# Token convolution, norms, two attentions, gated dense and expert feed-forward layer

A Trainium2 kernel in raw Bass, and a series of changes to it. Each change is traced through the code, then its result is given.

The kernel loops over G = 8 groups of T = 4 token tiles, and each tile holds two sequences of up to 64 slots on 128 partitions. The tensor engine does every transpose and matmul into the eight banks of `ps`. The vector and scalar engines move results out, compute norms, softmax and gated hidden units, and gpsimd computes the power-of-minus-half terms. The sync engine loads `x_in` for the next group and stores `y` for the current one. Counting semaphores order the engines, with thresholds linear in the group index `g` inside the loops, and five of them (`s_out`, `s_ss`, `s_down`, `s_hid`, `s_fd`) start at `PRIME` = 1, with every wait on them raised by the same 1.

## The inputs

The reference program's inputs, by name, type and shape:

~~~text
x: float32 [64, 125, 256]
L0_tok_conv_w: float32 [256, 256, 2]
L0_tok_conv_b: float32 [256]
L0_tok_ln_gamma: float32 [256]
L0_tok_ln_beta: float32 [256]
L0_attn_Wq: float32 [256, 256]
L0_attn_bq: float32 [256]
L0_attn_Wk: float32 [256, 256]
L0_attn_bk: float32 [256]
L0_attn_Wv: float32 [256, 256]
L0_attn_bv: float32 [256]
L0_attn_Wo: float32 [256, 256]
L0_attn_bo: float32 [256]
L0_ffn_wq: float32 [256, 256]
L0_ffn_wk: float32 [256, 256]
L0_ffn_wv: float32 [256, 256]
L0_ffn_wo: float32 [256, 256]
L0_ffn_w1: float32 [256, 1024]
L0_ffn_w2: float32 [1024, 256]
L0_ffn_w3: float32 [256, 1024]
L0_ffn_attn_norm_w: float32 [256]
L0_ffn_ff_norm_w: float32 [256]
L0_ffn_moe_norm_w: float32 [256]
L0_ffn_router_w: float32 [256, 8]
L0_ffn_ew1: float32 [8, 256, 256]
L0_ffn_ew2: float32 [8, 256, 256]
L0_ffn_ew3: float32 [8, 256, 256]
~~~

## The kernel

This version passes the check below.

~~~python
from contextlib import ExitStack
import concourse.bass as bass
from concourse import mybir
F32 = mybir.dt.float32
ACT = mybir.ActivationFunctionType
ALU = mybir.AluOpType
AX = mybir.AxisListType.X
P = 128
B, L, D = 64, 125, 256
TOK = (L + 1) // 2
SLOT = 64
T = 4
G = B // (2 * T)
C = D // P
GT = T * P
H, HD = 16, 16
VW = HD + 1
FF, E = 1024, 8
UE = E * 2
UD = FF // P
U = UE + UD
XC = 2 * D // P
EPS = 1e-5
NEG = -1e30
QSCALE = HD ** -0.5
ATT, DENSE, MOE = range(3)
DOWNS = E + UD
PRIME = 1
LINKS = 61
CONV_B, GAMMA, BETA, BV, BO, W_ATT, W_FF, W_MOE = range(8)
BQ, BK, MEVEN, MODD = 0, 2, 4, 5
def program(nc, x, rows, cols, ident_in, mask_in, lower_in, conv_w, attn_w, w1_in, w3_in, w2_in, router_in,
            ew1_in, ew3_in, ew2_in, out):
    ctx = ExitStack()
    with ctx:
        def sb(name, shape):
            return ctx.enter_context(nc.sbuf_tensor(name, shape, F32))
        def sem(name):
            return ctx.enter_context(nc.semaphore(name))
        convw = sb("convw", [P, XC, D])
        attnw = sb("attnw", [P, 8, C, D])
        w1 = sb("w1", [P, C, FF])
        w3 = sb("w3", [P, C, FF])
        w2 = sb("w2", [P, UD, D])
        ew1 = sb("ew1", [P, E, C, D])
        ew3 = sb("ew3", [P, E, C, D])
        ew2 = sb("ew2", [P, E, C, D])
        router = sb("router", [P, C, E])
        rowv = sb("rowv", [P, 8, D])
        colv = sb("colv", [P, 6])
        bqs = sb("bqs", [P, C])
        ident = sb("ident", [P, P])
        mask = sb("mask", [P, SLOT])
        lower = sb("lower", [P, E * E])
        x_in = sb("x_in", [P, T, 2 * D])
        xT = sb("xT", [P, XC, GT])
        h = sb("h", [P, T, D])
        n = sb("n", [P, T, D])
        hd = sb("hd", [P, T, D])
        nT = sb("nT", [P, C, GT])
        hdT = xT[:, 0:C, :]
        qT = sb("qT", [P, C, GT])
        kT = sb("kT", [P, C, 2, GT])
        v = sb("v", [P, T, H, VW])
        scores = sb("scores", [P, 2, H, SLOT])
        probs = sb("probs", [P, 2, H, 2 * SLOT])
        pT = sb("pT", [P, 2, T * P])
        o = sb("o", [P, T, D])
        oT = sb("oT", [P, C, GT])
        gate = sb("gate", [P, 2, GT])
        up = sb("up", [P, 2, GT])
        hidT = scores[:, :, :, :].rearrange("p a h k -> p (a h k)").rearrange("p (u r) -> p u r", u=4)
        moe = sb("moe", [P, T, D])
        y = sb("y", [P, T, D])
        def squares(j):
            return xT[:, C + j // 2, D * (j % 2):D * (j % 2) + D]
        bst = sb("bst", [P, T, 6])
        mv = sb("mv", [P, T, 2])
        vare = sb("vare", [P, T])
        rstd = sb("rstd", [P, T])
        fence = sb("fence", [P, 1])
        nhalf = sb("nhalf", [P, T])
        epsv = sb("epsv", [P, T])
        ss = sb("ss", [P, 3, T])
        msq = sb("msq", [P, 3, T])
        rms = sb("rms", [P, 3, T])
        mx = sb("mx", [P, H])
        rinv = sb("rinv", [P, H])
        lg = sb("lg", [P, T, E])
        pr = sb("pr", [P, T, E])
        rs = sb("rs", [P, T])
        gt = sb("gt", [P, T * E, E])
        eq = sb("eq", [P, T * E, E])
        rank = sb("rank", [P, T, E])
        cw = sb("cw", [P, T, E])
        ps = ctx.enter_context(nc.psum_tensor("ps", [P, 8, 512], F32))
        s_w = [sem(f"s_w{i}") for i in range(4)]
        s_x = sem("s_x")
        s_setup = sem("s_setup")
        s_pad = sem("s_pad")
        s_const = sem("s_const")
        s_fold = sem("s_fold")
        s_xt_ps = sem("s_xt_ps")
        s_xt_a = sem("s_xt_a")
        s_xt_v = sem("s_xt_v")
        s_conv = sem("s_conv")
        s_order = sem("s_order")
        s_var = sem("s_var")
        s_vare = sem("s_vare")
        s_rstd = sem("s_rstd")
        s_hn = sem("s_hn")
        s_n = sem("s_n")
        s_hbo = sem("s_hbo")
        s_nT_ps = sem("s_nT_ps")
        s_nT_a = sem("s_nT_a")
        s_nT_v = sem("s_nT_v")
        s_qk_ps = sem("s_qk_ps")
        s_q = sem("s_q")
        s_k = sem("s_k")
        s_v_ps = sem("s_v_ps")
        s_v0 = sem("s_v0")
        s_v1 = sem("s_v1")
        s_s_ps = sem("s_s_ps")
        s_s_read = sem("s_s_read")
        s_s_sub = sem("s_s_sub")
        s_p = sem("s_p")
        s_pT_ps = sem("s_pT_ps")
        s_pT_a = sem("s_pT_a")
        s_pT_v = sem("s_pT_v")
        s_pv = sem("s_pv")
        s_o = sem("s_o")
        s_oT_ps = sem("s_oT_ps")
        s_oT_a = sem("s_oT_a")
        s_oT_v = sem("s_oT_v")
        s_wo = sem("s_wo")
        s_h2 = sem("s_h2")
        s_ss = sem("s_ss")
        s_msq = sem("s_msq")
        s_rms = sem("s_rms")
        s_hd = sem("s_hd")
        s_lg_ps = sem("s_lg_ps")
        s_lgs = sem("s_lgs")
        s_lge = sem("s_lge")
        s_hdT_ps = sem("s_hdT_ps")
        s_hdT_a = sem("s_hdT_a")
        s_hdT_v = sem("s_hdT_v")
        s_up_ps = sem("s_up_ps")
        s_gate = sem("s_gate")
        s_hid = sem("s_hid")
        s_down = sem("s_down")
        s_moe = sem("s_moe")
        s_fd = sem("s_fd")
        s_y = sem("s_y")
        s_out = sem("s_out")
        block = ctx.enter_context(nc.Block())
        def head(r, c, e):
            return 8 * c + 2 * r + e
        @block.sync
        def _(sp):
            def load_x(g):
                for s in range(2):
                    src = x[g, :, s]
                    sp.dma_start(x_in[SLOT * s:SLOT * s + TOK - 1, :, :],
                                 src[:, 0:L - 1, :].rearrange("j (t k) i -> t j (k i)", k=2)).then_inc(s_x, 16)
                    sp.dma_start(x_in[SLOT * s + TOK - 1:SLOT * s + TOK, :, 0:D],
                                 src[:, L - 1:L, :].rearrange("j t i -> t j i")).then_inc(s_x, 16)
            def store_y(g):
                for s in range(2):
                    sp.dma_start(out[g, :, s].rearrange("j t i -> t j i"),
                                 y[SLOT * s:SLOT * s + TOK, :, :]).then_inc(s_out, 16)
            sp.dma_start(ident[:], ident_in).then_inc(s_w[0], 16)
            sp.dma_start(mask[:], mask_in).then_inc(s_w[0], 16)
            sp.dma_start(lower[:], lower_in).then_inc(s_w[0], 16)
            sp.dma_start(colv[:], cols).then_inc(s_w[0], 16)
            sp.dma_start(rowv[:], rows).then_inc(s_w[0], 16)
            sp.wait_ge(s_pad, 2)
            load_x(0)
            sp.dma_start(convw[:], conv_w).then_inc(s_w[1], 16)
            sp.dma_start(attnw[:], attn_w).then_inc(s_w[1], 16)
            sp.dma_start(router[:], router_in).then_inc(s_w[2], 16)
            sp.dma_start(ew1[:], ew1_in).then_inc(s_w[2], 16)
            sp.dma_start(ew3[:], ew3_in).then_inc(s_w[2], 16)
            sp.dma_start(ew2[:], ew2_in).then_inc(s_w[2], 16)
            sp.dma_start(w1[:], w1_in).then_inc(s_w[3], 16)
            sp.dma_start(w3[:], w3_in).then_inc(s_w[3], 16)
            sp.dma_start(w2[:], w2_in).then_inc(s_w[3], 16)
            sp.sem_inc(s_out, PRIME)
            with sp.Fori(0, G - 1) as g:
                sp.wait_ge(s_xt_ps, g * XC + XC)
                load_x(g + 1)
                sp.wait_ge(s_y, g + 1)
                store_y(g)
            sp.wait_ge(s_y, G)
            store_y(G - 1)
            sp.wait_ge(s_out, PRIME + G * 32)
        @block.gpsimd
        def _(pool):
            pool.memset(x_in[:, 0:2, :], 0.0).then_inc(s_pad, 1)
            pool.memset(x_in[:, 2:4, :], 0.0).then_inc(s_pad, 1)
            pool.memset(nhalf[:], -0.5).then_inc(s_const, 1)
            pool.memset(epsv[:], EPS).then_inc(s_const, 1)
            pool.wait_ge(s_const, 2)
            pool.wait_ge(s_w[0], 80)
            with pool.Fori(0, G) as g:
                def power(k):
                    pool.wait_ge(s_var, g * 3 + k + 1)
                    pool.tensor_tensor(vare[:], mv[:, :, 1], epsv[:], ALU.add).then_inc(s_vare, 1)
                    pool.wait_ge(s_vare, g * 3 + k + 1)
                    pool.tensor_tensor(rstd[:], vare[:], nhalf[:], ALU.pow).then_inc(s_rstd, 1)
                def rms_power(k, at):
                    pool.wait_ge(s_ss, PRIME + g * (3 * T) + T * (k + 1))
                    pool.tensor_tensor(msq[:, at, :], ss[:, at, :], epsv[:], ALU.add).then_inc(s_msq, 1)
                    pool.wait_ge(s_msq, g * 3 + k + 1)
                    pool.tensor_tensor(rms[:, at, :], msq[:, at, :], nhalf[:], ALU.pow).then_inc(s_rms, 1)
                power(0)
                power(1)
                pool.wait_ge(s_n, g * (2 * T) + T)
                pool.tensor_tensor(h[:], h[:], rowv[:, BO:BO + 1, :].broadcast_to([P, T, D]), ALU.add).then_inc(s_hbo, 1)
                power(2)
                rms_power(0, ATT)
                rms_power(1, MOE)
                rms_power(2, DENSE)
        @block.scalar
        def _(act):
            act.wait_ge(s_w[0], 80)
            act.wait_ge(s_setup, 4)
            act.sem_inc(s_ss, PRIME)
            with act.Fori(0, G) as g:
                act.wait_ge(s_ss, PRIME + g * (3 * T))
                for c in range(0, XC, 2):
                    act.wait_ge(s_xt_ps, g * XC + c + 1)
                    act.activation(xT[:, c, :], ps[:, c, :], ACT.Copy).then_inc(s_xt_a, 1)
                for a in range(2):
                    act.wait_ge(s_nT_ps, g * 4 + 2 * a + 1)
                    act.activation(nT[:, 0, :], ps[:, 0, :], ACT.Copy).then_inc(s_nT_a, 1)
                    for c in range(C):
                        act.wait_ge(s_qk_ps, g * 8 + 4 * a + c + 1)
                        bias = bqs[:, c:c + 1] if a == 0 else 0.0
                        act.activation(qT[:, c, :], ps[:, 2 + c, :], ACT.Identity, bias=bias, scale=QSCALE).then_inc(s_q, 1)
                    if a == 1:
                        for j in range(T):
                            act.wait_ge(s_v_ps, g * 8 + 4 * a + j + 1)
                            act.activation(v[:, j, :, 0:HD], ps[:, (6 + j) % 8, 0:D].rearrange("p (h d) -> p h d", d=HD),
                                           ACT.Copy).then_inc(s_v1, 1)
                    def exps(j):
                        k = 4 * a + j
                        act.wait_ge(s_s_sub, g * 8 + k + 1)
                        if k >= 2:
                            act.wait_ge(s_pT_ps, g * 32 + 4 * (k - 1))
                        for s in range(2):
                            rows = slice(SLOT * s, SLOT * s + SLOT)
                            act.activation(probs[rows, j % 2, :, SLOT * s:SLOT * s + SLOT], scores[rows, j % 2, :, :],
                                           ACT.Exp).then_inc(s_p, 1)
                    def evac(j):
                        for q in range(4):
                            k = 4 * (4 * a + j) + q
                            act.wait_ge(s_pT_ps, g * 32 + k + 1)
                            if k >= 2:
                                act.wait_ge(s_pv, g * 32 + k - 1)
                            act.activation(pT[:, q % 2, :], ps[:, 4 + q % 2, :], ACT.Copy).then_inc(s_pT_a, 1)
                    exps(0)
                    for j in range(T):
                        if j + 1 < T:
                            exps(j + 1)
                        if a == 1 and j == 1:
                            act.wait_ge(s_lgs, g + 1)
                            act.activation(lg[:], lg[:], ACT.Exp).then_inc(s_lge, 1)
                        evac(j)
                    act.wait_ge(s_oT_ps, g * 4 + 2 * a + 1)
                    act.activation(oT[:, 0, :], ps[:, 0, :], ACT.Copy).then_inc(s_oT_a, 1)
                for j in range(T):
                    act.wait_ge(s_wo, g * 8 + T + j + 1)
                    act.activation(squares(j), ps[:, 4 + j, 0:D], ACT.Square, scale=D ** -0.5, accum_out=ss[:, ATT, j:j + 1]).then_inc(s_ss, 1)
                def gates(i):
                    act.wait_ge(s_up_ps, g * U + i + 1)
                    if i >= 2:
                        act.wait_ge(s_hid, PRIME + g * U + i - 1)
                    act.activation(gate[:, i % 2, :], ps[:, 2 * (i % 2), :], ACT.Tanh, scale=0.5).then_inc(s_gate, 1)
                for i in range(U):
                    if i == UE:
                        act.wait_ge(s_hdT_ps, g * 2 + 1)
                        act.activation(hdT[:, 0, :], ps[:, 0, :], ACT.Copy).then_inc(s_hdT_a, 1)
                    gates(i)
                    if i == UE + 1:
                        act.wait_ge(s_moe, g * E + E)
                        for j in range(T):
                            act.activation(o[:, j, :], moe[:, j, :], ACT.Square, scale=D ** -0.5, accum_out=ss[:, MOE, j:j + 1]).then_inc(s_ss, 1)
                act.wait_ge(s_down, PRIME + g * DOWNS + DOWNS)
                for j in range(T):
                    act.activation(squares(j), ps[:, 4 + j, 0:D], ACT.Square, scale=D ** -0.5, accum_out=ss[:, DENSE, j:j + 1]).then_inc(s_ss, 1)
        @block.tensor
        def _(pe):
            pe.wait_ge(s_w[0], 80)
            pe.wait_ge(s_setup, 4)
            pe.wait_ge(s_fold, 1)
            pe.wait_ge(s_w[1], 32)
            pe.wait_ge(s_w[2], 64)
            pe.wait_ge(s_w[3], 48)
            def project(dst, left, right, rows, chunks):
                for c in range(chunks):
                    mm = pe.matmul(dst, left(c), right(c), start=(c == 0), stop=(c == chunks - 1))
                return mm
            pe.sem_inc(s_down, PRIME)
            with pe.Fori(0, G) as g:
                pe.wait_ge(s_x, g * 64 + 64)
                pe.wait_ge(s_hid, PRIME + g * U)
                for c in range(XC):
                    for j in range(T):
                        mm = pe.transpose(ps[:, c, P * j:P * j + P], x_in[:, j, P * c:P * c + P], ident[:])
                    mm.then_inc(s_xt_ps, 1)
                pe.wait_ge(s_xt_a, g * 2 + 2)
                pe.wait_ge(s_xt_v, g * 2 + 2)
                pe.wait_ge(s_fd, PRIME + g * T)
                for j in range(T):
                    project(ps[:, 4 + j, 0:D], lambda c: xT[:, c, P * j:P * j + P], lambda c: convw[:, c, :], P, XC)\
                        .then_inc(s_conv, 1)
                def turn(src, bank, done):
                    for c in range(C):
                        for j in range(T):
                            mm = pe.transpose(ps[:, bank + c, P * j:P * j + P], src[:, j, P * c:P * c + P], ident[:])
                        mm.then_inc(done, 1)
                for a in range(2):
                    wq, wk, wv, wo = (attnw[:, 4 * a + i, :, :] for i in range(4))
                    pe.wait_ge(s_n, g * (2 * T) + T * (a + 1))
                    turn(n, 0, s_nT_ps)
                    pe.wait_ge(s_nT_a, g * 2 + a + 1)
                    pe.wait_ge(s_nT_v, g * 2 + a + 1)
                    for w, bank in ((wq, 2), (wk, 4)):
                        for c in range(C):
                            project(ps[:, bank + c, :], lambda k: w[:, k, P * c:P * c + P], lambda k: nT[:, k, :], P, C)\
                                .then_inc(s_qk_ps, 1)
                    for j in range(T):
                        project(ps[:, (6 + j) % 8, 0:D], lambda k: nT[:, k, P * j:P * j + P], lambda k: wv[:, k, :], P, C)\
                            .then_inc(s_v_ps, 1)
                    def score(j):
                        k = 4 * a + j
                        if j == 0:
                            pe.wait_ge(s_q, g * 4 + 2 * a + 2)
                            pe.wait_ge(s_k, g * 4 + 2 * a + 2)
                            pe.wait_ge(s_v1 if a else s_v0, g * 4 + 4)
                        else:
                            pe.wait_ge(s_s_read, g * 8 + k)
                        for r in range(4):
                            rows = slice(32 * r, 32 * r + 32)
                            for c in range(C):
                                for s in range(2):
                                    at = P * j + SLOT * s
                                    dst = ps[SLOT * s:SLOT * s + SLOT, r, 2 * SLOT * c:2 * SLOT * (c + 1)]
                                    mm = pe.matmul(dst.rearrange("p (e k) -> p e k", e=2), qT[rows, c, at:at + SLOT],
                                                   kT[rows, c, :, at:at + SLOT], start=True, stop=True)
                        mm.then_inc(s_s_ps, 1)
                    def weigh(j):
                        k = 4 * a + j
                        pe.wait_ge(s_p, g * 16 + 2 * k + 2)
                        for q in range(4):
                            if 4 * k + q >= 2:
                                pe.wait_ge(s_pT_a, g * 32 + 4 * k + q - 1)
                            for i in range(4):
                                mm = pe.transpose(ps[:, 4 + q % 2, P * i:P * i + P], probs[:, j % 2, 4 * q + i, :], ident[:])
                            mm.then_inc(s_pT_ps, 1)
                            if q >= 1:
                                values(j, q - 1)
                        values(j, 3)
                    def values(j, q):
                        k = 4 * a + j
                        pe.wait_ge(s_pT_a, g * 32 + 4 * k + q + 1)
                        if q == 0 and j >= 1:
                            pe.wait_ge(s_o, g * 8 + k)
                        for i in range(4):
                            at = head(q, i // 2, i % 2)
                            mm = pe.matmul(ps[:, 6, VW * at:VW * at + VW], pT[:, q % 2, P * i:P * i + P], v[:, j, at, :],
                                           start=True, stop=True)
                        mm.then_inc(s_pv, 1)
                    score(0)
                    if a == 1:
                        for j in range(T):
                            mm = project(ps[:, 7, E * j:E * j + E], lambda k: nT[:, k, P * j:P * j + P],
                                         lambda k: router[:, k, :], P, C)
                        mm.then_inc(s_lg_ps, 1)
                    for j in range(T):
                        if j + 1 < T:
                            score(j + 1)
                        weigh(j)
                    pe.wait_ge(s_o, g * 8 + 4 * a + 4)
                    turn(o, 0, s_oT_ps)
                    pe.wait_ge(s_oT_a, g * 2 + a + 1)
                    pe.wait_ge(s_oT_v, g * 2 + a + 1)
                    if a == 1:
                        pe.wait_ge(s_lgs, g + 1)
                    for j in range(T):
                        project(ps[:, 4 + j, 0:D], lambda k: oT[:, k, P * j:P * j + P], lambda k: wo[:, k, :], P, C)\
                            .then_inc(s_wo, 1)
                def ups(i):
                    if i >= 2:
                        pe.wait_ge(s_hid, PRIME + g * U + i - 1)
                    for which, bank in ((0, 0), (1, 1)):
                        if i < UE:
                            w = (ew1, ew3)[which][:, i // 2, :, P * (i % 2):P * (i % 2) + P]
                            src = nT
                        else:
                            w = (w1, w3)[which][:, :, P * (i - UE):P * (i - UE) + P]
                            src = hdT
                        mm = project(ps[:, 2 * (i % 2) + bank, :], lambda k: w[:, k, :], lambda k: src[:, k, :], P, C)
                    mm.then_inc(s_up_ps, 1)
                def down_expert(e):
                    pe.wait_ge(s_hid, PRIME + g * U + 2 * e + 2)
                    if e == 0:
                        pe.wait_ge(s_hd, g + 1)
                    if e >= 2:
                        pe.wait_ge(s_moe, g * E + e - 1)
                    for j in range(T):
                        mm = project(ps[:, 4 + 2 * (e % 2) + j // 2, D * (j % 2):D * (j % 2) + D],
                                     lambda k: hidT[:, (2 * e + k) % 4, P * j:P * j + P], lambda k: ew2[:, e, k, :], P, C)
                    mm.then_inc(s_down, 1)
                def down_dense(d):
                    pe.wait_ge(s_hid, PRIME + g * U + UE + d + 1)
                    if d == 0:
                        pe.wait_ge(s_moe, g * E + E)
                    for j in range(T):
                        mm = pe.matmul(ps[:, 4 + j, 0:D], hidT[:, d % 4, P * j:P * j + P], w2[:, d, :],
                                       start=(d == 0), stop=(d == UD - 1))
                    mm.then_inc(s_down, 1)
                ups(0)
                for e in range(E):
                    ups(2 * e + 1)
                    if e < E - 1:
                        ups(2 * e + 2)
                        down_expert(e)
                pe.wait_ge(s_hid, PRIME + g * U + UE - 1)
                turn(hd, 0, s_hdT_ps)
                down_expert(E - 1)
                pe.wait_ge(s_hdT_a, g + 1)
                pe.wait_ge(s_hdT_v, g + 1)
                ups(UE)
                for d in range(UD):
                    if d + 1 < UD:
                        ups(UE + d + 1)
                    down_dense(d)
        @block.vector
        def _(dve):
            order = [0]
            base = 3
            dve.memset(probs[:, 0, :, :], 0.0).then_inc(s_setup, 1)
            dve.memset(probs[:, 1, :, :], 0.0).then_inc(s_setup, 1)
            dve.memset(v[:, :, :, HD:VW], 1.0).then_inc(s_setup, 1)
            dve.wait_ge(s_w[0], 80)
            dve.tensor_scalar(bqs[:], colv[:, BQ:BQ + C], QSCALE, None, ALU.mult).then_inc(s_setup, 1)
            dve.wait_ge(s_w[1], 32)
            for c in range(XC):
                at = P * (c % 2)
                fold = dve.scalar_tensor_tensor(out=convw[:, c, at:at + P], in0=ident[:], scalar=0.5,
                                                in1=convw[:, c, at:at + P], op0=ALU.mult, op1=ALU.add)
            fold.then_inc(s_fold, 1)
            dve.sem_inc(s_hid, PRIME)
            dve.sem_inc(s_fd, PRIME)
            with dve.Fori(0, G) as g:
                def link(ins):
                    order[0] += 1
                    ins.then_inc(s_order, 1)
                    dve.wait_ge(s_order, g * LINKS + order[0])
                def layernorm(k, dst, last):
                    for j in range(T):
                        ins = dve.bn_stats(bst[:, j, :], h[:, j, :])
                    link(ins)
                    dve.memset(fence[:], 0.0)
                    for j in range(T):
                        ins = dve.bn_aggr(mv[:, j, :], bst[:, j, :])
                    ins.then_inc(s_var, 1)
                    dve.wait_ge(s_rstd, g * 3 + k + 1)
                    for j in range(T):
                        ins = dve.tensor_scalar(dst[:, j, :], h[:, j, :], mv[:, j, 0:1], rstd[:, j:j + 1],
                                                ALU.subtract, ALU.mult)
                        if last:
                            ins.then_inc(s_n, 1)
                    if not last:
                        link(ins)
                for c in range(1, XC, 2):
                    dve.wait_ge(s_xt_ps, g * XC + c + 1)
                    dve.tensor_copy(xT[:, c, :], ps[:, c, :]).then_inc(s_xt_v, 1)
                for j in range(T):
                    dve.wait_ge(s_conv, g * 4 + j + 1)
                    ins = dve.tensor_tensor(h[:, j, :], ps[:, 4 + j, 0:D], rowv[:, CONV_B, :], ALU.add)
                link(ins)
                layernorm(0, h, False)
                link(dve.tensor_tensor(h[:], h[:], rowv[:, GAMMA:GAMMA + 1, :].broadcast_to([P, T, D]), ALU.mult))
                link(dve.tensor_tensor(h[:], h[:], rowv[:, BETA:BETA + 1, :].broadcast_to([P, T, D]), ALU.add))
                layernorm(1, n, True)
                for a in range(2):
                    dve.wait_ge(s_nT_ps, g * 4 + 2 * a + 2)
                    dve.tensor_copy(nT[:, 1, :], ps[:, 1, :]).then_inc(s_nT_v, 1)
                    for c in range(C):
                        dve.wait_ge(s_qk_ps, g * 8 + 4 * a + 2 + c + 1)
                        for e in range(2):
                            m = colv[:, MEVEN + e:MEVEN + e + 1]
                            if a == 0:
                                ins = dve.tensor_scalar(kT[:, c, e, :], ps[:, 4 + c, :], colv[:, BK + c:BK + c + 1], m,
                                                        ALU.add, ALU.mult)
                            else:
                                ins = dve.tensor_scalar(kT[:, c, e, :], ps[:, 4 + c, :], m, None, ALU.mult)
                        ins.then_inc(s_k, 1)
                    if a == 0:
                        for j in range(T):
                            dve.wait_ge(s_v_ps, g * 8 + j + 1)
                            dve.tensor_tensor(v[:, j, :, 0:HD], ps[:, (6 + j) % 8, 0:D].rearrange("p (h d) -> p h d", d=HD),
                                              rowv[:, BV, :].rearrange("p (h d) -> p h d", d=HD), ALU.add).then_inc(s_v0, 1)
                    def before(j):
                        k = 4 * a + j
                        dve.wait_ge(s_s_ps, g * 8 + k + 1)
                        if k >= 2:
                            dve.wait_ge(s_p, g * 16 + 2 * (k - 1))
                        sc = scores[:, j % 2, :, :]
                        dve.tensor_tensor(sc.rearrange("p (r q) k -> p r q k", r=4),
                                          ps[:, 0:4, 0:4 * SLOT].rearrange("p r (q k) -> p r q k", q=4),
                                          mask[:, :].unsqueeze(1).unsqueeze(1).broadcast_to([P, 4, 4, SLOT]),
                                          ALU.add).then_inc(s_s_read, 1)
                        dve.wait_ge(s_s_read, g * 8 + k + 1)
                        link(dve.tensor_reduce(mx[:], sc, AX, ALU.max))
                        dve.tensor_tensor(sc, sc, mx[:].unsqueeze(2).broadcast_to([P, H, SLOT]), ALU.subtract)\
                           .then_inc(s_s_sub, 1)
                    def after(j):
                        k = 4 * a + j
                        dve.wait_ge(s_pv, g * 32 + 4 * k + 4)
                        ov = ps[:, 6, 0:H * VW].rearrange("p (h d) -> p h d", d=VW)
                        link(dve.reciprocal(rinv[:], ov[:, :, HD]))
                        dve.tensor_tensor(o[:, j, :].rearrange("p (h d) -> p h d", d=HD), ov[:, :, 0:HD],
                                          rinv[:].unsqueeze(2).broadcast_to([P, H, HD]), ALU.mult).then_inc(s_o, 1)
                    before(0)
                    for j in range(T):
                        if j + 1 < T:
                            before(j + 1)
                        if a == 1 and j == 0:
                            dve.wait_ge(s_lg_ps, g + 1)
                            lp = ps[:, 7, 0:T * E].rearrange("p (j e) -> p j e", e=E)
                            link(dve.tensor_reduce(rs[:], lp, AX, ALU.max))
                            dve.tensor_tensor(lg[:], lp, rs[:].unsqueeze(2).broadcast_to([P, T, E]), ALU.subtract)\
                               .then_inc(s_lgs, 1)
                        if a == 1 and j == 2:
                            dve.wait_ge(s_lge, g + 1)
                            link(dve.tensor_reduce(rs[:], lg[:], AX, ALU.add))
                            link(dve.reciprocal(rs[:], rs[:]))
                            link(dve.tensor_tensor(pr[:], lg[:], rs[:].unsqueeze(2).broadcast_to([P, T, E]), ALU.mult))
                            other = pr[:].unsqueeze(2).broadcast_to([P, T, E, E])
                            own = pr[:].unsqueeze(3).broadcast_to([P, T, E, E])
                            g4 = gt[:].rearrange("p (j e) f -> p j e f", e=E)
                            e4 = eq[:].rearrange("p (j e) f -> p j e f", e=E)
                            dve.tensor_tensor(g4, other, own, ALU.is_gt)
                            link(dve.tensor_tensor(e4, other, own, ALU.is_equal))
                            low = lower[:].unsqueeze(1).broadcast_to([P, T, E * E])
                            ev = eq[:].rearrange("p (j e) f -> p j (e f)", e=E)
                            link(dve.tensor_tensor(ev, ev, low, ALU.mult))
                            link(dve.tensor_tensor(gt[:], gt[:], eq[:], ALU.add))
                            link(dve.tensor_reduce(rank[:].rearrange("p j e -> p (j e)"), gt[:], AX, ALU.add))
                            link(dve.scalar_tensor_tensor(out=cw[:], in0=rank[:], scalar=1.5, in1=pr[:],
                                                          op0=ALU.is_lt, op1=ALU.mult))
                        after(j)
                    dve.wait_ge(s_oT_ps, g * 4 + 2 * a + 2)
                    dve.tensor_copy(oT[:, 1, :], ps[:, 1, :]).then_inc(s_oT_v, 1)
                    if a == 0:
                        dve.wait_ge(s_hbo, g + 1)
                        for j in range(T):
                            dve.wait_ge(s_wo, g * 8 + j + 1)
                            ins = dve.tensor_tensor(h[:, j, :], ps[:, 4 + j, 0:D], h[:, j, :], ALU.add)
                        link(ins)
                        layernorm(2, n, True)
                dve.wait_ge(s_rms, g * 3 + 1)
                for j in range(T):
                    ins = dve.scalar_tensor_tensor(out=hd[:, j, :], in0=ps[:, 4 + j, 0:D], scalar=rms[:, ATT, j:j + 1],
                                                   in1=rowv[:, W_ATT, :], op0=ALU.mult, op1=ALU.mult)
                link(ins)
                dve.tensor_tensor(hd[:], hd[:], n[:], ALU.add).then_inc(s_hd, 1)
                def hidden(i):
                    dve.wait_ge(s_gate, g * U + i + 1)
                    if i < 4:
                        dve.wait_ge(s_down, PRIME + g * DOWNS)
                    else:
                        dve.wait_ge(s_down, PRIME + g * DOWNS + ((i - 4) // 2 + 1 if i - 4 < UE else E + i - 4 - UE + 1))
                    link(dve.scalar_tensor_tensor(out=up[:, i % 2, :], in0=gate[:, i % 2, :], scalar=1.0,
                                                  in1=ps[:, 2 * (i % 2), :], op0=ALU.add, op1=ALU.mult))
                    dve.scalar_tensor_tensor(out=hidT[:, i % 4, :], in0=up[:, i % 2, :], scalar=0.5,
                                             in1=ps[:, 2 * (i % 2) + 1, :], op0=ALU.mult, op1=ALU.mult).then_inc(s_hid, 1)
                def collect(e):
                    dve.wait_ge(s_down, PRIME + g * DOWNS + e + 1)
                    if e:
                        dve.wait_ge(s_moe, g * E + e)
                    for j in range(T):
                        src = ps[:, 4 + 2 * (e % 2) + j // 2, D * (j % 2):D * (j % 2) + D]
                        if e == 0:
                            ins = dve.tensor_scalar(moe[:, j, :], src, cw[:, j, e:e + 1], None, ALU.mult)
                        else:
                            ins = dve.scalar_tensor_tensor(out=moe[:, j, :], in0=src, scalar=cw[:, j, e:e + 1],
                                                           in1=moe[:, j, :], op0=ALU.mult, op1=ALU.add)
                    ins.then_inc(s_moe, 1)
                hidden(0)
                for e in range(E):
                    hidden(2 * e + 1)
                    if e < E - 1:
                        hidden(2 * e + 2)
                        collect(e)
                dve.wait_ge(s_hdT_ps, g * 2 + 2)
                dve.tensor_copy(hdT[:, 1, :], ps[:, 1, :]).then_inc(s_hdT_v, 1)
                collect(E - 1)
                for i in range(UE, U):
                    hidden(i)
                dve.wait_ge(s_out, PRIME + g * 32)
                link(dve.tensor_tensor(y[:], h[:], hd[:], ALU.add))
                for at, k, vec in ((MOE, 1, W_MOE), (DENSE, 2, W_FF)):
                    dve.wait_ge(s_rms, g * 3 + k + 1)
                    for j in range(T):
                        src = moe[:, j, :] if at == MOE else ps[:, 4 + j, 0:D]
                        ins = dve.scalar_tensor_tensor(out=o[:, j, :], in0=src, scalar=rms[:, at, j:j + 1],
                                                       in1=rowv[:, vec, :], op0=ALU.mult, op1=ALU.mult)
                        if at == DENSE:
                            ins.then_inc(s_fd, 1)
                    if at == MOE:
                        link(ins)
                        link(dve.tensor_tensor(y[:], y[:], o[:], ALU.add))
                    else:
                        dve.wait_ge(s_fd, PRIME + g * T + T)
                        dve.tensor_tensor(y[:], y[:], o[:], ALU.add).then_inc(s_y, 1)
            assert order[0] == LINKS
def kernel(x, L0_tok_conv_w, L0_tok_conv_b, L0_tok_ln_gamma, L0_tok_ln_beta, L0_attn_Wq, L0_attn_bq, L0_attn_Wk,
           L0_attn_bk, L0_attn_Wv, L0_attn_bv, L0_attn_Wo, L0_attn_bo, L0_ffn_wq, L0_ffn_wk, L0_ffn_wv, L0_ffn_wo,
           L0_ffn_w1, L0_ffn_w2, L0_ffn_w3, L0_ffn_attn_norm_w, L0_ffn_ff_norm_w, L0_ffn_moe_norm_w, L0_ffn_router_w,
           L0_ffn_ew1, L0_ffn_ew2, L0_ffn_ew3):
    import numpy as np
    import concourse.bacc as bacc
    from concourse.bass_utils import run_bass_kernel_spmd
    def contraction_first(w):
        w = np.asarray(w)
        w = w.reshape(w.shape[:-2] + (w.shape[-2] // P, P, w.shape[-1]))
        return np.ascontiguousarray(np.moveaxis(w, -2, 0))
    def per_feature(b):
        return np.asarray(b).reshape(C, P).T
    rows = np.stack([np.asarray(b) for b in (L0_tok_conv_b, L0_tok_ln_gamma, L0_tok_ln_beta, L0_attn_bv, L0_attn_bo,
                                             L0_ffn_attn_norm_w, L0_ffn_ff_norm_w, L0_ffn_moe_norm_w)])
    even = (np.arange(P) % 32 < HD).astype(np.float32)[:, None]
    row = np.arange(P)[:, None] % SLOT
    arrays = {
        "x": np.asarray(x).reshape(G, T, 2, L, D),
        "rows": np.ascontiguousarray(np.broadcast_to(rows, (P,) + rows.shape)),
        "cols": np.concatenate([per_feature(L0_attn_bq), per_feature(L0_attn_bk), even, 1 - even], axis=1),
        "ident": np.eye(P, dtype=np.float32),
        "mask": np.where(np.arange(SLOT)[None, :] <= row, 0.0, NEG).astype(np.float32),
        "lower": np.ascontiguousarray(np.broadcast_to(np.tril(np.ones((E, E), np.float32), -1).reshape(1, -1), (P, E * E))),
        "conv_w": contraction_first(np.asarray(L0_tok_conv_w).transpose(2, 1, 0).reshape(2 * D, D)),
        "attn_w": contraction_first(np.stack([np.asarray(w).T for w in (L0_attn_Wq, L0_attn_Wk, L0_attn_Wv, L0_attn_Wo)]
                                             + [np.asarray(w) for w in (L0_ffn_wq, L0_ffn_wk, L0_ffn_wv, L0_ffn_wo)])),
        "w1": contraction_first(L0_ffn_w1),
        "w3": contraction_first(L0_ffn_w3),
        "w2": contraction_first(L0_ffn_w2),
        "router": contraction_first(L0_ffn_router_w),
        "ew1": contraction_first(L0_ffn_ew1),
        "ew3": contraction_first(L0_ffn_ew3),
        "ew2": contraction_first(L0_ffn_ew2),
    }
    nc = bacc.Bacc("TRN2", target_bir_lowering=False, num_devices=1)
    arrays = {f"in_{k}": np.ascontiguousarray(a) for k, a in arrays.items()}
    aps = [nc.dram_tensor(k, a.shape, F32, kind="ExternalInput").ap() for k, a in arrays.items()]
    out = nc.dram_tensor("out", (G, T, 2, TOK, D), F32, kind="ExternalOutput").ap()
    program(nc, *aps, out)
    r = run_bass_kernel_spmd(nc, [arrays], core_ids=[0])
    return r.results[0]["out"].reshape(B, TOK, D)
~~~

## The check

Each version is built for the chip and then run in the instruction-level simulator with its race detector on. The run must end, and the outputs must be finite and agree with the reference within bounds. A version can fail by a data race (a PSUM bank conflict among them), a semaphore race, a deadlock, NaN or inf, wrong values, a read of memory that it has not written, or a refusal by the build. The simulator fills memory that was never written with NaN and refuses most reads of bytes that still belong to an earlier tile.

## Change 1, to the kernel above

~~~diff
--- before.py
+++ after.py
@@ -579,7 +579,7 @@
                     dve.scalar_tensor_tensor(out=hidT[:, i % 4, :], in0=up[:, i % 2, :], scalar=0.5,
                                              in1=ps[:, 2 * (i % 2) + 1, :], op0=ALU.mult, op1=ALU.mult).then_inc(s_hid, 1)
                 def collect(e):
-                    dve.wait_ge(s_down, PRIME + g * DOWNS + e + 1)
+                    dve.wait_ge(s_down, g * DOWNS + e + 1)
                     if e:
                         dve.wait_ge(s_moe, g * E + e)
                     for j in range(T):
@@ -601,7 +601,7 @@
                 collect(E - 1)
                 for i in range(UE, U):
                     hidden(i)
-                dve.wait_ge(s_out, PRIME + g * 32)
+                dve.wait_ge(s_out, g * 32)
                 link(dve.tensor_tensor(y[:], h[:], hd[:], ALU.add))
                 for at, k, vec in ((MOE, 1, W_MOE), (DENSE, 2, W_FF)):
                     dve.wait_ge(s_rms, g * 3 + k + 1)
@@ -615,8 +615,9 @@
                         link(ins)
                         link(dve.tensor_tensor(y[:], y[:], o[:], ALU.add))
                     else:
-                        dve.wait_ge(s_fd, PRIME + g * T + T)
+                        dve.wait_ge(s_fd, g * T + T)
                         dve.tensor_tensor(y[:], y[:], o[:], ALU.add).then_inc(s_y, 1)
+            print("LINKS", order[0])
             assert order[0] == LINKS
 def kernel(x, L0_tok_conv_w, L0_tok_conv_b, L0_tok_ln_gamma, L0_tok_ln_beta, L0_attn_Wq, L0_attn_bq, L0_attn_Wk,
            L0_attn_bk, L0_attn_Wv, L0_attn_bv, L0_attn_Wo, L0_attn_bo, L0_ffn_wq, L0_ffn_wk, L0_ffn_wv, L0_ffn_wo,
~~~

The change drops `PRIME` from three vector-engine waits, on `s_down` in `collect`, on `s_out` before the write of `y` and on `s_fd` before the last add, keeps the priming increments, and prints the link count. Two things are to be checked: whether `collect(e)` reads `ps` only after the last matmul of `down_expert(e)`, and whether `y` is rewritten only after both earlier `store_y` transfers have landed.

`pe.sem_inc(s_down, PRIME)` puts 1 on `s_down` before the loop, and `down_expert(0)` adds its 1 only on the last of its eight matmuls into banks 4 and 5. In group 0 `collect(0)` now waits for 0 + 0 + 1, which the priming alone meets. The vector engine arrives there after `hidden(2)`, whose `s_gate` wait leads back through `gates(2)` to `ups(2)`, and the tensor engine issues `ups(2)` before `down_expert(0)`. Nothing therefore orders the read of `ps[:, 4, 0:256]` after those matmuls. The Trainium skill's page "PSUM — Partial Sum Buffer" states that two engines on one bank and quadrant at once collide, whichever bytes they touch.

Two transfers of `store_y` add 32 per group, so group 1's wait for 32 passes at 1 + 31, with one transfer unfinished while `y` is rewritten. The `s_fd` wait is also one short, since 1 + 3 meets 4. Both waits stand after every `collect` call of their group, so bank 4 in `collect(0)` of group 0 is met first.

Verdict: it fails with a data race.

Result: the version failed with a data race.

~~~text
PsumBankConflict: PSUM bank conflict (core 0): DVE READ(ps) and the earlier PE WRITE(ps) both use PSUM bank 4, partitions 0-31, and nothing orders them: the earlier instruction is PE instruction #520 and engine DVE is only synchronized with PE instructions through #516. Two engines may not access one 2048-byte PSUM bank within the same 32-partition quadrant at the same time, reads included and whether or not their bytes overlap (here partitions 0-127 on PE and 0-127 on DVE): the bank is one single-ported RAM per partition and the hardware does not arbitrate. On trn2 the NEFF runs to completion and NRT reports TRAINIUM_NC_ERROR_TYPE_PSUM_COLLISION (NRT_EXEC_COMPLETED_WITH_ERR, code 1004), a colliding read can return corrupted data and a colliding Activation or DVE write is mostly dropped; measured for every pairing of a PE write, an Activation read or write and a DVE read or write in one block, clean across quadrants and across banks. Order the two with a semaphore wait, or put them on different banks. (neuron-cc's scheduler fences such pairs, in a pass concourse does not run; Tile serializes the accesses to each PSUM bank.)
[cut]
~~~

## Change 2, to the kernel above

~~~diff
--- before.py
+++ after.py
@@ -601,7 +601,7 @@
                 collect(E - 1)
                 for i in range(UE, U):
                     hidden(i)
-                dve.wait_ge(s_out, PRIME + g * 32)
+                dve.wait_ge(s_out, g * 32)
                 link(dve.tensor_tensor(y[:], h[:], hd[:], ALU.add))
                 for at, k, vec in ((MOE, 1, W_MOE), (DENSE, 2, W_FF)):
                     dve.wait_ge(s_rms, g * 3 + k + 1)
@@ -615,8 +615,9 @@
                         link(ins)
                         link(dve.tensor_tensor(y[:], y[:], o[:], ALU.add))
                     else:
-                        dve.wait_ge(s_fd, PRIME + g * T + T)
+                        dve.wait_ge(s_fd, g * T + T)
                         dve.tensor_tensor(y[:], y[:], o[:], ALU.add).then_inc(s_y, 1)
+            print("LINKS", order[0])
             assert order[0] == LINKS
 def kernel(x, L0_tok_conv_w, L0_tok_conv_b, L0_tok_ln_gamma, L0_tok_ln_beta, L0_attn_Wq, L0_attn_bq, L0_attn_Wk,
            L0_attn_bk, L0_attn_Wv, L0_attn_bv, L0_attn_Wo, L0_attn_bo, L0_ffn_wq, L0_ffn_wk, L0_ffn_wv, L0_ffn_wo,
~~~

The change drops `PRIME` from the vector engine's waits on `s_out` and `s_fd` near the end of each group, leaves the priming increments of both semaphores in place, and prints the link count. Two things are to be checked: whether `y` is overwritten only after every byte of the previous group's `store_y` has been read, and whether the final add reads `o` only after all T dense writes have completed.

`sp.sem_inc(s_out, PRIME)` starts `s_out` at 1, and the two transfers of each `store_y` add 16 each. In group 0 the vector engine waits for 0, and no store of `y` has been issued. In group 1 it waits for 32, which 1 + 31 reaches. The Trainium skill's page "DMA: Bandwidth & Descriptors" says only the full 16 of a transfer means that its data landed, so `y` can be overwritten under an unfinished store. That fault first appears in group 1.

`dve.sem_inc(s_fd, PRIME)` starts `s_fd` at 1, and the four DENSE writes of `o[:, j, :]` add 1 each. At the end of group 0 the wait asks for 0 * 4 + 4 = 4, which 1 + 3 reaches. The fourth write, of `o[:, 3, :]`, may still be running when the next instruction adds all of `o[:]` into `y[:]`. Both run on the vector engine, and the page "VectorE: DVE Perf Modes" says its drain does not make a read after write safe without a semaphore. Group 0 precedes group 1, so this read of `o` is the race met first.

Verdict: it fails with a data race.

Result: the version failed with a data race.

~~~text
RaceCondition: Single-core race (core 0)
READ(o) without proper synchronization with prior op WRITE(o) which is DVE instruction #222, but this READ is only synchronized with DVE instructions through #221.
Prior Instruction I-2323 : DVE TensorScalarPtr out=[dt.float32@o_set+768:[[1024, 128], [1, 256]]] in=[dt.float32@ps_set+3584:[[4096, 128], [1, 256]], dt.float32@rms_set+7:[[12, 128], [1, 1]], dt.float32@rowv_set+1536:[[2048, 128], [1, 256]]] op0=AluOpType.mult reverse0=False op1=AluOpType.mult reverse1=False apply_transpose=False is_tensor_scalar_addr=False is_scalar_tensor_tensor=True is_tensor_tensor_scan=False negate_second_output=False  update:S[s_fd]++1
[cut]
~~~

## Change 3, to the kernel above

~~~diff
--- before.py
+++ after.py
@@ -208,7 +208,7 @@
                     pool.wait_ge(s_vare, g * 3 + k + 1)
                     pool.tensor_tensor(rstd[:], vare[:], nhalf[:], ALU.pow).then_inc(s_rstd, 1)
                 def rms_power(k, at):
-                    pool.wait_ge(s_ss, PRIME + g * (3 * T) + T * (k + 1))
+                    pool.wait_ge(s_ss, g * (3 * T) + T * (k + 1))
                     pool.tensor_tensor(msq[:, at, :], ss[:, at, :], epsv[:], ALU.add).then_inc(s_msq, 1)
                     pool.wait_ge(s_msq, g * 3 + k + 1)
                     pool.tensor_tensor(rms[:, at, :], msq[:, at, :], nhalf[:], ALU.pow).then_inc(s_rms, 1)
@@ -224,9 +224,7 @@
         def _(act):
             act.wait_ge(s_w[0], 80)
             act.wait_ge(s_setup, 4)
-            act.sem_inc(s_ss, PRIME)
             with act.Fori(0, G) as g:
-                act.wait_ge(s_ss, PRIME + g * (3 * T))
                 for c in range(0, XC, 2):
                     act.wait_ge(s_xt_ps, g * XC + c + 1)
                     act.activation(xT[:, c, :], ps[:, c, :], ACT.Copy).then_inc(s_xt_a, 1)
~~~

The change removes the priming increment of `s_ss`, drops `PRIME` from the wait in `rms_power`, and deletes the scalar engine's wait on `s_ss` at the top of its loop. Two things are to be checked: whether the next group's copy into `xT[:, 2, :]` is ordered after the `squares` writes to those bytes, and whether each `rms_power` wait still covers all T accumulations into its row of `ss`.

`squares(0)` and `squares(1)` are the two halves of `xT[:, 2, :]`, because `C + j // 2` is 2 for them. A group ends with four DENSE `ACT.Square` writes there and in `xT[:, 3, :]`. In the next group the scalar engine copies `ps[:, 2, :]` into `xT[:, 2, :]` after waiting only on `s_xt_ps`.

Those transposes wait on `s_x` and on `s_hid` at `PRIME + g * U`. The last `s_hid` increment is `hidden(23)`, which needs the Tanh of `gates(23)`, and that Tanh precedes the DENSE squares. The tensor engine's `s_fd` wait does depend on them, through `rms_power(2, DENSE)`, but it stands after the transposes. No wait before that copy reports that `squares(0)` has completed, and queue order alone is not completion. The copy is a write over an unfinished write.

The `rms_power` waits hold. Each group adds 4 ATT, 4 MOE and 4 DENSE increments in that order, and with no priming the thresholds 4, 8 and 12 match them exactly. The unordered write to `xT` decides.

Verdict: it fails with a data race.

Result: the version failed with a data race.

~~~text
RaceCondition: Single-core race (core 0)
WRITE(xT) without proper synchronization with prior op WRITE(xT) which is Activation instruction #97, but this WRITE is only synchronized with Activation instructions through #96.
Prior Instruction I-581 : ACT Activation wait:S[s_down]>=R[Activation_tmp_578] out=[dt.float32@xT_set+1024:[[2048, 128], [1, 256]], dt.float32@ss_set+4:[[12, 128], [1, 1]]] in=[dt.float32@ps_set+2048:[[4096, 128], [1, 256]], 0, 0.0625, 0] func=ActivationFunctionType.Square  update:S[s_ss]++1
Current Instruction I-200 : ACT Activation wait:S[s_xt_ps]>=R[Activation_tmp_197] out=[dt.float32@xT_set+1024:[[2048, 128], [1, 512]]] in=[dt.float32@ps_set+1024:[[4096, 128], [1, 512]], 0, 1, 0] func=ActivationFunctionType.Copy  update:S[s_xt_a]++1
~~~

## Change 4, to the kernel above

~~~diff
--- before.py
+++ after.py
@@ -285,7 +285,7 @@
                         act.wait_ge(s_moe, g * E + E)
                         for j in range(T):
                             act.activation(o[:, j, :], moe[:, j, :], ACT.Square, scale=D ** -0.5, accum_out=ss[:, MOE, j:j + 1]).then_inc(s_ss, 1)
-                act.wait_ge(s_down, PRIME + g * DOWNS + DOWNS)
+                act.wait_ge(s_down, g * DOWNS + DOWNS)
                 for j in range(T):
                     act.activation(squares(j), ps[:, 4 + j, 0:D], ACT.Square, scale=D ** -0.5, accum_out=ss[:, DENSE, j:j + 1]).then_inc(s_ss, 1)
         @block.tensor
@@ -300,10 +300,9 @@
                 for c in range(chunks):
                     mm = pe.matmul(dst, left(c), right(c), start=(c == 0), stop=(c == chunks - 1))
                 return mm
-            pe.sem_inc(s_down, PRIME)
             with pe.Fori(0, G) as g:
                 pe.wait_ge(s_x, g * 64 + 64)
-                pe.wait_ge(s_hid, PRIME + g * U)
+                pe.wait_ge(s_hid, g * U)
                 for c in range(XC):
                     for j in range(T):
                         mm = pe.transpose(ps[:, c, P * j:P * j + P], x_in[:, j, P * c:P * c + P], ident[:])
@@ -571,15 +570,15 @@
                 def hidden(i):
                     dve.wait_ge(s_gate, g * U + i + 1)
                     if i < 4:
-                        dve.wait_ge(s_down, PRIME + g * DOWNS)
+                        dve.wait_ge(s_down, g * DOWNS)
                     else:
-                        dve.wait_ge(s_down, PRIME + g * DOWNS + ((i - 4) // 2 + 1 if i - 4 < UE else E + i - 4 - UE + 1))
+                        dve.wait_ge(s_down, g * DOWNS + ((i - 4) // 2 + 1 if i - 4 < UE else E + i - 4 - UE + 1))
                     link(dve.scalar_tensor_tensor(out=up[:, i % 2, :], in0=gate[:, i % 2, :], scalar=1.0,
                                                   in1=ps[:, 2 * (i % 2), :], op0=ALU.add, op1=ALU.mult))
                     dve.scalar_tensor_tensor(out=hidT[:, i % 4, :], in0=up[:, i % 2, :], scalar=0.5,
                                              in1=ps[:, 2 * (i % 2) + 1, :], op0=ALU.mult, op1=ALU.mult).then_inc(s_hid, 1)
                 def collect(e):
-                    dve.wait_ge(s_down, PRIME + g * DOWNS + e + 1)
+                    dve.wait_ge(s_down, g * DOWNS + e + 1)
                     if e:
                         dve.wait_ge(s_moe, g * E + e)
                     for j in range(T):
~~~

The change removes the priming increment of `s_down` and `PRIME` from its waits, and also drops `PRIME` from the tensor engine's loop-top wait on `s_hid`, which stays primed. Two things are to be checked: whether every wait on `s_down` still counts the matmul group it needs, and whether the next group's transposes into `ps` start only after `hidden(U - 1)` has read its banks.

Each group adds 8 increments to `s_down` in `down_expert` and 8 in `down_dense`, which is DOWNS = 16. Four waits name the semaphore: the scalar engine's before the DENSE squares, two in `hidden` and one in `collect`. All four fall by 1 together with the starting count. `collect(e)` needs e + 1 increments of its group, the squares need 16, and `hidden(i)` for i >= 4 needs the matmul group that read `hidT` slot `i % 4` for `hidden(i - 4)`. In group 0 the wait for i < 4 is 0, when no down matmul has read `hidT` slot `i`.

`s_hid` still starts at 1, so the loop-top wait for `g * U` is met with 23 of the previous group's 24 `hidden` calls done. The tensor engine has already executed `down_dense(7)` of that group, which waits for `PRIME + g * U + UE + d + 1`, in that group 1 + 24g + 24. That count includes `hidden(23)`, the last reader of banks 2 and 3. The transposes into banks 0 to 3 follow this wait in the same program, so they start after it.

Verdict: it passes the check.

Result: the version passed the check.

## Change 5, on top of change 4

~~~diff
--- before.py
+++ after.py
@@ -25,7 +25,6 @@
 QSCALE = HD ** -0.5
 ATT, DENSE, MOE = range(3)
 DOWNS = E + UD
-PRIME = 1
 LINKS = 61
 CONV_B, GAMMA, BETA, BV, BO, W_ATT, W_FF, W_MOE = range(8)
 BQ, BK, MEVEN, MODD = 0, 2, 4, 5
@@ -184,7 +183,6 @@
             sp.dma_start(w1[:], w1_in).then_inc(s_w[3], 16)
             sp.dma_start(w3[:], w3_in).then_inc(s_w[3], 16)
             sp.dma_start(w2[:], w2_in).then_inc(s_w[3], 16)
-            sp.sem_inc(s_out, PRIME)
             with sp.Fori(0, G - 1) as g:
                 sp.wait_ge(s_xt_ps, g * XC + XC)
                 load_x(g + 1)
@@ -192,7 +190,7 @@
                 store_y(g)
             sp.wait_ge(s_y, G)
             store_y(G - 1)
-            sp.wait_ge(s_out, PRIME + G * 32)
+            sp.wait_ge(s_out, G * 32)
         @block.gpsimd
         def _(pool):
             pool.memset(x_in[:, 0:2, :], 0.0).then_inc(s_pad, 1)
@@ -208,7 +206,7 @@
                     pool.wait_ge(s_vare, g * 3 + k + 1)
                     pool.tensor_tensor(rstd[:], vare[:], nhalf[:], ALU.pow).then_inc(s_rstd, 1)
                 def rms_power(k, at):
-                    pool.wait_ge(s_ss, PRIME + g * (3 * T) + T * (k + 1))
+                    pool.wait_ge(s_ss, g * (3 * T) + T * (k + 1))
                     pool.tensor_tensor(msq[:, at, :], ss[:, at, :], epsv[:], ALU.add).then_inc(s_msq, 1)
                     pool.wait_ge(s_msq, g * 3 + k + 1)
                     pool.tensor_tensor(rms[:, at, :], msq[:, at, :], nhalf[:], ALU.pow).then_inc(s_rms, 1)
@@ -224,9 +222,8 @@
         def _(act):
             act.wait_ge(s_w[0], 80)
             act.wait_ge(s_setup, 4)
-            act.sem_inc(s_ss, PRIME)
             with act.Fori(0, G) as g:
-                act.wait_ge(s_ss, PRIME + g * (3 * T))
+                act.wait_ge(s_ss, g * (3 * T))
                 for c in range(0, XC, 2):
                     act.wait_ge(s_xt_ps, g * XC + c + 1)
                     act.activation(xT[:, c, :], ps[:, c, :], ACT.Copy).then_inc(s_xt_a, 1)
@@ -274,7 +271,7 @@
                 def gates(i):
                     act.wait_ge(s_up_ps, g * U + i + 1)
                     if i >= 2:
-                        act.wait_ge(s_hid, PRIME + g * U + i - 1)
+                        act.wait_ge(s_hid, g * U + i - 1)
                     act.activation(gate[:, i % 2, :], ps[:, 2 * (i % 2), :], ACT.Tanh, scale=0.5).then_inc(s_gate, 1)
                 for i in range(U):
                     if i == UE:
@@ -309,7 +306,7 @@
                     mm.then_inc(s_xt_ps, 1)
                 pe.wait_ge(s_xt_a, g * 2 + 2)
                 pe.wait_ge(s_xt_v, g * 2 + 2)
-                pe.wait_ge(s_fd, PRIME + g * T)
+                pe.wait_ge(s_fd, g * T)
                 for j in range(T):
                     project(ps[:, 4 + j, 0:D], lambda c: xT[:, c, P * j:P * j + P], lambda c: convw[:, c, :], P, XC)\
                         .then_inc(s_conv, 1)
@@ -391,7 +388,7 @@
                             .then_inc(s_wo, 1)
                 def ups(i):
                     if i >= 2:
-                        pe.wait_ge(s_hid, PRIME + g * U + i - 1)
+                        pe.wait_ge(s_hid, g * U + i - 1)
                     for which, bank in ((0, 0), (1, 1)):
                         if i < UE:
                             w = (ew1, ew3)[which][:, i // 2, :, P * (i % 2):P * (i % 2) + P]
@@ -402,7 +399,7 @@
                         mm = project(ps[:, 2 * (i % 2) + bank, :], lambda k: w[:, k, :], lambda k: src[:, k, :], P, C)
                     mm.then_inc(s_up_ps, 1)
                 def down_expert(e):
-                    pe.wait_ge(s_hid, PRIME + g * U + 2 * e + 2)
+                    pe.wait_ge(s_hid, g * U + 2 * e + 2)
                     if e == 0:
                         pe.wait_ge(s_hd, g + 1)
                     if e >= 2:
@@ -412,7 +409,7 @@
                                      lambda k: hidT[:, (2 * e + k) % 4, P * j:P * j + P], lambda k: ew2[:, e, k, :], P, C)
                     mm.then_inc(s_down, 1)
                 def down_dense(d):
-                    pe.wait_ge(s_hid, PRIME + g * U + UE + d + 1)
+                    pe.wait_ge(s_hid, g * U + UE + d + 1)
                     if d == 0:
                         pe.wait_ge(s_moe, g * E + E)
                     for j in range(T):
@@ -425,7 +422,7 @@
                     if e < E - 1:
                         ups(2 * e + 2)
                         down_expert(e)
-                pe.wait_ge(s_hid, PRIME + g * U + UE - 1)
+                pe.wait_ge(s_hid, g * U + UE - 1)
                 turn(hd, 0, s_hdT_ps)
                 down_expert(E - 1)
                 pe.wait_ge(s_hdT_a, g + 1)
@@ -450,8 +447,6 @@
                 fold = dve.scalar_tensor_tensor(out=convw[:, c, at:at + P], in0=ident[:], scalar=0.5,
                                                 in1=convw[:, c, at:at + P], op0=ALU.mult, op1=ALU.add)
             fold.then_inc(s_fold, 1)
-            dve.sem_inc(s_hid, PRIME)
-            dve.sem_inc(s_fd, PRIME)
             with dve.Fori(0, G) as g:
                 def link(ins):
                     order[0] += 1
@@ -600,7 +595,7 @@
                 collect(E - 1)
                 for i in range(UE, U):
                     hidden(i)
-                dve.wait_ge(s_out, PRIME + g * 32)
+                dve.wait_ge(s_out, g * 32)
                 link(dve.tensor_tensor(y[:], h[:], hd[:], ALU.add))
                 for at, k, vec in ((MOE, 1, W_MOE), (DENSE, 2, W_FF)):
                     dve.wait_ge(s_rms, g * 3 + k + 1)
@@ -614,8 +609,9 @@
                         link(ins)
                         link(dve.tensor_tensor(y[:], y[:], o[:], ALU.add))
                     else:
-                        dve.wait_ge(s_fd, PRIME + g * T + T)
+                        dve.wait_ge(s_fd, g * T + T)
                         dve.tensor_tensor(y[:], y[:], o[:], ALU.add).then_inc(s_y, 1)
+            print("LINKS", order[0])
             assert order[0] == LINKS
 def kernel(x, L0_tok_conv_w, L0_tok_conv_b, L0_tok_ln_gamma, L0_tok_ln_beta, L0_attn_Wq, L0_attn_bq, L0_attn_Wk,
            L0_attn_bk, L0_attn_Wv, L0_attn_bv, L0_attn_Wo, L0_attn_bo, L0_ffn_wq, L0_ffn_wk, L0_ffn_wv, L0_ffn_wo,
~~~

The change deletes the constant `PRIME`, the remaining priming increments of `s_out`, `s_ss`, `s_hid` and `s_fd`, and the term in their waits, and prints the link count. Two things are to be checked: whether every wait on these semaphores falls by exactly the increment removed from it, and whether the waits whose threshold becomes zero in the first group guard accesses that need no earlier producer or reader.

`s_out` gains 32 per group, `s_ss` 12, `s_fd` 4 and `s_hid` 24. The diff lowers by 1 two waits on each of the first three, and on `s_hid` those in `gates`, `ups`, `down_expert`, `down_dense` and before `turn(hd, 0, s_hdT_ps)`. Each keeps its meaning: `ups(i)` at `g * U + i - 1` still needs `hidden(i - 2)`, and `down_dense(d)` still needs `hidden(UE + d)`. The sixth `s_hid` wait, at the loop top, stood at `g * U` in the version it starts from. With the priming gone it asks for all 24 calls of every earlier group, none of which needs the coming group. `s_down` carried no priming there.

In group 0 four of the waits on these semaphores ask for 0. `s_ss` guards `xT` before any Square wrote it, `s_hid` guards banks 0 to 3 before any `hidden` read, `s_fd` guards banks 4 to 7 before any dense result existed, and `s_out` guards `y` before any store. Setup keeps its own waits on `s_setup` and `s_fold`. No `link` call changes, so the count stays 61.

Verdict: it passes the check.

Result: the version passed the check.

## Change 6, to the kernel above

~~~diff
--- before.py
+++ after.py
@@ -208,7 +208,7 @@
                     pool.wait_ge(s_vare, g * 3 + k + 1)
                     pool.tensor_tensor(rstd[:], vare[:], nhalf[:], ALU.pow).then_inc(s_rstd, 1)
                 def rms_power(k, at):
-                    pool.wait_ge(s_ss, PRIME + g * (3 * T) + T * (k + 1))
+                    pool.wait_ge(s_ss, g * (3 * T) + T * (k + 1))
                     pool.tensor_tensor(msq[:, at, :], ss[:, at, :], epsv[:], ALU.add).then_inc(s_msq, 1)
                     pool.wait_ge(s_msq, g * 3 + k + 1)
                     pool.tensor_tensor(rms[:, at, :], msq[:, at, :], nhalf[:], ALU.pow).then_inc(s_rms, 1)
@@ -224,9 +224,8 @@
         def _(act):
             act.wait_ge(s_w[0], 80)
             act.wait_ge(s_setup, 4)
-            act.sem_inc(s_ss, PRIME)
             with act.Fori(0, G) as g:
-                act.wait_ge(s_ss, PRIME + g * (3 * T))
+                act.wait_ge(s_ss, g * (3 * T))
                 for c in range(0, XC, 2):
                     act.wait_ge(s_xt_ps, g * XC + c + 1)
                     act.activation(xT[:, c, :], ps[:, c, :], ACT.Copy).then_inc(s_xt_a, 1)
@@ -274,7 +273,7 @@
                 def gates(i):
                     act.wait_ge(s_up_ps, g * U + i + 1)
                     if i >= 2:
-                        act.wait_ge(s_hid, PRIME + g * U + i - 1)
+                        act.wait_ge(s_hid, g * U + i - 1)
                     act.activation(gate[:, i % 2, :], ps[:, 2 * (i % 2), :], ACT.Tanh, scale=0.5).then_inc(s_gate, 1)
                 for i in range(U):
                     if i == UE:
~~~

The change removes the priming increment of `s_ss` and `PRIME` from both its waits, and drops `PRIME` from the wait on `s_hid` in `gates`, where `s_hid` stays primed. Two things are to be checked: whether `gates(i)` overwrites `gate[:, i % 2, :]` only after `hidden(i - 2)` has read it, and whether the waits on `s_ss` still cover all the accumulations they name.

`dve.sem_inc(s_hid, PRIME)` still starts `s_hid` at 1, so `gates(i)` at `g * U + i - 1` passes after i - 2 `hidden` calls of its group, one fewer than `hidden(i - 2)` requires. For i = 2 in group 0 the threshold is 1, met by the priming alone. `gates(i)` first waits for `s_up_ps` at `g * U + i + 1`, which the last matmul of `ups(i)` supplies. `ups(i)` itself waits for `PRIME + g * U + i - 1`, and for i = 2 in group 0 that is 2, the priming plus `hidden(0)`. The first instruction of `hidden(i - 2)` reads `gate`, and `link` waits for it before the second instruction adds to `s_hid`. The read is therefore complete before the Tanh overwrites `gate[:, i % 2, :]`.

`s_ss` has two waits, and both fall by the 1 that its starting count loses. Each group adds 4 ATT, 4 MOE and 4 DENSE increments. `rms_power` asks for 4, 8 and 12 within its group, and the loop top asks for 12 per earlier group, which covers the last `squares` writes to `xT`. In group 0 it asks for 0, before any of them.

Verdict: it passes the check.

Result: the version passed the check.
